# Five-engine raw Bass kernel for cross-attention adjacency plus BitLinear FFN: hand-written semaphores, weight quantisation prologue, iterative top-k threshold with a fallback, pipelined tile loop

A Trainium2 kernel in raw Bass, reviewed for correctness before it was run.

## The reference

~~~python
import numpy as np
import jax
import jax.numpy as jnp
def _softmax(x, axis=-1):
    return jax.nn.softmax(x, axis=axis)
def _gelu(x):
    return jax.nn.gelu(x, approximate=True)
def _silu(x):
    return jax.nn.silu(x)
def _sigmoid(x):
    return jax.nn.sigmoid(x)
def _layernorm(x, axis=-1, eps=1e-05):
    m = jnp.mean(x, axis=axis, keepdims=True)
    v = jnp.var(x, axis=axis, keepdims=True)
    return (x - m) / jnp.sqrt(v + eps)
def _scatter_add(tgt, idx, src, axis=0):
    return tgt.at[idx].add(src)
def _segment_sum(src, seg, n):
    return jax.ops.segment_sum(src, seg, n)
kernel_name = 'mk_xattn_ffn_d1_seqx_r4_c53b2c'
def setup_inputs(seed: int=0):
    np.random.seed(seed)
    _w = jnp.asarray
    def _rec_inputs():
        import jax
        import jax.numpy as jnp
        _rk = jax.random.key(seed)
        x = 0.5 + 0.2887 * jax.random.normal(jax.random.fold_in(_rk, 1), (4, 512, 512), jnp.float32)
        _lenS = 512 - jax.random.randint(jax.random.fold_in(_rk, 7), (4,), 0, max(1, 512 // 4) + 1, jnp.int32)
        _lenS2 = 512 - jax.random.randint(jax.random.fold_in(_rk, 8), (4,), 0, max(1, 512 // 4) + 1, jnp.int32)
        _ctx_512P = jax.random.normal(jax.random.fold_in(_rk, 11), (4, 16, 128), jnp.float32)
        _ctx_512c = jax.random.dirichlet(jax.random.fold_in(_rk, 511), 0.3 * jnp.ones((16,), jnp.float32), (4, 512))
        _ctx_512t = jnp.einsum('bsk,bkd->bsd', _ctx_512c, _ctx_512P)
        _ctx_512t = _ctx_512t * jax.lax.rsqrt(jnp.mean(jnp.square(_ctx_512t)) + 1e-12) * 0.953939
        ctx_512 = -0.000392918 + 0.999932 * (_ctx_512t + 0.3 * jax.random.normal(jax.random.fold_in(_rk, 611), (4, 512, 128), jnp.float32))
        return (x, ctx_512)
    x, ctx_512 = _rec_inputs()
    def _L0_xattn_setup():
        import jax, jax.numpy as jnp
        import numpy as np
        B, N, D = (16, 512, 128)
        H = 4
        TOP_K_RATIO = 0.3
        key = jax.random.key(seed)
        k1, k2, k3, k4 = jax.random.split(key, 4)
        h = jax.random.normal(k1, (B, N, D), dtype=jnp.float32)
        adj_raw = jax.random.uniform(k2, (B, N, N), dtype=jnp.float32)
        lim = 1.0 / np.sqrt(D)
        Wq = jax.random.uniform(k3, (D, D), minval=-lim, maxval=lim, dtype=jnp.float32)
        Wk = jax.random.uniform(k4, (D, D), minval=-lim, maxval=lim, dtype=jnp.float32)
        gamma_raw = jnp.float32(-0.85)
        return {'h': h, 'adj_raw': adj_raw, 'Wq': Wq, 'Wk': Wk, 'gamma_raw': gamma_raw}
    _L0_xattn_all = _L0_xattn_setup()
    _L0_xattn_in = {k: v for k, v in _L0_xattn_all.items() if k in ('Wq', 'Wk', 'gamma_raw')}
    del _L0_xattn_all
    def _L0_ffn_setup():
        import jax, jax.numpy as jnp
        import numpy as np
        EPS = 1e-05
        RMS_EPS = 1e-06
        def _rmsnorm(x):
            return x * jax.lax.rsqrt(jnp.mean(x * x, axis=-1, keepdims=True) + RMS_EPS)
        def _act_quant(x):
            scale = 127.0 / jnp.clip(jnp.max(jnp.abs(x), axis=-1, keepdims=True), EPS)
            q = jnp.round(jnp.clip(x * scale, -128.0, 127.0)) / scale
            return x + jax.lax.stop_gradient(q - x)
        def _weight_quant(w):
            scale = 1.0 / jnp.clip(jnp.mean(jnp.abs(w)), EPS)
            q = jnp.round(jnp.clip(w * scale, -1.0, 1.0)) / scale
            return w + jax.lax.stop_gradient(q - w)
        def _bitlinear(x, w):
            xq = _act_quant(_rmsnorm(x))
            wq = _weight_quant(w)
            return jnp.einsum('bsi,oi->bso', xq, wq)
        key = jax.random.key(seed)
        k1, k2, k3, k4 = jax.random.split(key, 4)
        B, S, D, F = (2, 512, 512, 2048)
        x = jax.random.normal(k1, (B, S, D), dtype=jnp.float32)
        w_gate = jax.random.normal(k2, (F, D), dtype=jnp.float32) * 0.02
        w_up = jax.random.normal(k3, (F, D), dtype=jnp.float32) * 0.02
        w_down = jax.random.normal(k4, (D, F), dtype=jnp.float32) * 0.02
        return {'x': x, 'w_gate': w_gate, 'w_up': w_up, 'w_down': w_down}
    _L0_ffn_all = _L0_ffn_setup()
    _L0_ffn_in = {k: v for k, v in _L0_ffn_all.items() if k in ('w_gate', 'w_up', 'w_down')}
    del _L0_ffn_all
    return {'x': x, 'ctx_512': ctx_512, 'L0_xattn_Wq': _L0_xattn_in['Wq'], 'L0_xattn_Wk': _L0_xattn_in['Wk'], 'L0_xattn_gamma_raw': _L0_xattn_in['gamma_raw'], 'L0_ffn_w_gate': _L0_ffn_in['w_gate'], 'L0_ffn_w_up': _L0_ffn_in['w_up'], 'L0_ffn_w_down': _L0_ffn_in['w_down']}
def reference(x, ctx_512, L0_xattn_Wq, L0_xattn_Wk, L0_xattn_gamma_raw, L0_ffn_w_gate, L0_ffn_w_up, L0_ffn_w_down):
    import jax
    import jax.numpy as jnp
    def _L0_xattn_ref(h, adj_raw, Wq, Wk, gamma_raw):
        import jax, jax.numpy as jnp
        import numpy as np
        B, N, D = (16, 512, 128)
        H = 4
        TOP_K_RATIO = 0.3
        b, n, dm = h.shape
        d = dm // H
        Q = (h @ Wq.T).reshape(b, n, H, d).transpose(0, 2, 1, 3)
        K = (h @ Wk.T).reshape(b, n, H, d).transpose(0, 2, 1, 3)
        sim = jnp.einsum('bhnd,bhmd->bnm', Q, K) / (jnp.sqrt(jnp.float32(d)) * H)
        k = max(1, int(n * TOP_K_RATIO))
        topk_vals = jax.lax.top_k(sim, k)[0]
        threshold = topk_vals[:, :, -1:]
        sparse_mask = (sim >= threshold).astype(sim.dtype)
        A_learned = jax.nn.sigmoid(sim) * sparse_mask
        A_learned = (A_learned + jnp.swapaxes(A_learned, -1, -2)) * 0.5
        gamma = jax.nn.sigmoid(gamma_raw)
        return (1.0 - gamma) * adj_raw + gamma * A_learned
    def _L0_ffn_ref(x, w_gate, w_up, w_down):
        import jax, jax.numpy as jnp
        import numpy as np
        EPS = 1e-05
        RMS_EPS = 1e-06
        def _rmsnorm(x):
            return x * jax.lax.rsqrt(jnp.mean(x * x, axis=-1, keepdims=True) + RMS_EPS)
        def _act_quant(x):
            scale = 127.0 / jnp.clip(jnp.max(jnp.abs(x), axis=-1, keepdims=True), EPS)
            q = jnp.round(jnp.clip(x * scale, -128.0, 127.0)) / scale
            return x + jax.lax.stop_gradient(q - x)
        def _weight_quant(w):
            scale = 1.0 / jnp.clip(jnp.mean(jnp.abs(w)), EPS)
            q = jnp.round(jnp.clip(w * scale, -1.0, 1.0)) / scale
            return w + jax.lax.stop_gradient(q - w)
        def _bitlinear(x, w):
            xq = _act_quant(_rmsnorm(x))
            wq = _weight_quant(w)
            return jnp.einsum('bsi,oi->bso', xq, wq)
        gate = jax.nn.silu(_bitlinear(x, w_gate))
        up = _bitlinear(x, w_up)
        return _bitlinear(gate * up, w_down)
    x = x + _L0_xattn_ref(ctx_512, _layernorm(x, axis=-1), L0_xattn_Wq, L0_xattn_Wk, L0_xattn_gamma_raw)
    x = x + _L0_ffn_ref(_layernorm(x, axis=-1), L0_ffn_w_gate, L0_ffn_w_up, L0_ffn_w_down)
    return x
_drawn_inputs = setup_inputs
def setup_inputs(seed=0):
    import zlib
    import numpy as np
    out = dict(_drawn_inputs(seed))
    spreads = {}
    factors = {}
    for name, (base, spread) in spreads.items():
        noise = np.random.default_rng([zlib.crc32(name.encode()), seed]).standard_normal(out[name].shape)
        drawn = base * np.exp(spread * noise) if base else spread * noise
        out[name] = jnp.asarray(drawn.astype(out[name].dtype))
    for name, factor in factors.items():
        out[name] = (out[name] * factor).astype(out[name].dtype)
    return out
~~~

## The kernel

A first version; none has passed the check yet.

The kernel computes the whole layer on one core. It forms `sim` through a folded `M = Wq^T Wk`, finds each row's 153rd largest value by a short threshold search, and adds the symmetrised masked sigmoid and the layernorm to X. The FFN then runs on integer-valued bf16 operands. The three weight matrices are scaled, rounded with a magic constant and transposed by DMA in a prologue that overlaps batch 0's attention. In the main loop the attention of batch b+1 is cut into 16 steps and interleaved with gate/up, squares, requantise and down for the 16 tiles of the FFN. If any row's count misses the 8-wide window, a bisection branch on the vector engine recomputes the exact threshold.

~~~python
from contextlib import ExitStack
import concourse.bass as bass
from concourse import mybir
P = 128
F32 = mybir.dt.float32
BF16 = mybir.dt.bfloat16
I32 = mybir.dt.int32
ALU = mybir.AluOpType
ACT = mybir.ActivationFunctionType
AX = mybir.AxisListType
RMAX = bass.bass_isa.ReduceOp.max
MAGIC = 12582912.0
BIG = 3.0e38
HEADS, TOP_K_RATIO = 4, 0.3
LN_EPS, RMS_EPS, Q_EPS = 1e-5, 1e-6, 1e-5
def build(nc, x, ctx_h, Wq, Wk, gamma_raw, w_gate, w_up, w_down, out):
    B, N, D = x.shape
    DM = ctx_h.shape[2]
    F = w_gate.shape[0]
    NT = N // P
    KD = D // P
    NU = F // 512
    KF = F // P
    TILES = B * NT
    GROUP = 2048
    K_TOP = max(1, int(N * TOP_K_RATIO))
    SIM_SCALE = 1.0 / (float(DM // HEADS) ** 0.5 * HEADS)
    AIM = K_TOP - 4.5
    START_Z = 0.525
    STEPS = (1 / 170, 1 / 250, 1 / 250, 1 / 500)
    BISECTIONS = 300
    assert NT == 4 and DM == P and NU == 4 and N == D == 512
    with ExitStack() as stack:
        def sb(name, shape, dt=F32):
            return stack.enter_context(nc.sbuf_tensor(name, shape, dt))
        def ps(name, shape, dt=F32):
            return stack.enter_context(nc.psum_tensor(name, shape, dt))
        def sem(name):
            return stack.enter_context(nc.semaphore(name))
        X = sb("X", [P, B, NT, D])
        C = sb("C", [P, B, NT, DM])
        WgT = sb("WgT", [P, F // P, KD, P], BF16)
        WuT = sb("WuT", [P, F // P, KD, P], BF16)
        WdT = sb("WdT", [P, KF, D], BF16)
        identf = sb("identf", [P, P])
        onesf = sb("onesf", [P, P])
        wqk = sb("wqk", [P, 2, DM])
        M = sb("M", [P, DM])
        iota8 = sb("iota8", [P, 8])
        halfc = sb("halfc", [P, 8])
        gam = sb("gam", [P, 8])
        wsum = sb("wsum", [P, 3, 4])
        wm = sb("wm", [P, 3])
        ws = sb("ws", [P, 3])
        S0 = sb("S0", [P, 4 * GROUP])
        S1 = sb("S1", [P, 4 * GROUP])
        wq_b = sb("wq_b", [P, 2, GROUP], BF16)
        S0b = S0[:, :].bitcast(BF16)
        hq = S0b[:, 0:2 * F].rearrange("p (a f) -> p a f", a=2)
        hqT = S0b[:, 2 * F:4 * F].rearrange("p (a k m) -> p a k m", a=2, k=KF)
        sg = S0[:, 2 * F:2 * F + 1024].rearrange("p (a f) -> p a f", a=2)
        junk_a = S0b[:, 4 * F + 2048:6 * F + 2048].rearrange("p (a f) -> p a f", a=4)
        h = S1[:, 0:2 * F].rearrange("p (a f) -> p a f", a=2)
        yh = S1[:, 2 * F:3 * F]
        hT = sb("hT", [P, 2, N])
        GT = sb("GT", [P, 2, N])
        sim = sb("sim", [P, NT, N])
        sig = sb("sig", [P, NT, N])
        mask = sb("mask", [P, N])
        below = sb("below", [P, N])
        junk_s = sb("junk_s", [P, NT, N], BF16)
        qx = sb("qx", [P, NT, D], BF16)
        xqT = sb("xqT", [P, NT, KD, P], BF16)
        bnx = sb("bnx", [P, NT, 6])
        mvx = sb("mvx", [P, NT, 2])
        bns = sb("bns", [P, NT, 6])
        mvs = sb("mvs", [P, NT, 2])
        lnc = sb("lnc", [P, 4, NT])
        srch = sb("srch", [P, 12, NT])
        sd, nthr, thr_t, sdg2, sdg3, cs, cnt, step_t, c_fin, idx, thr, ptmp = (srch[:, k, :] for k in range(12))
        m8 = sb("m8", [P, NT, 8])
        pick = sb("pick", [P, NT, 8])
        miss = sb("miss", [P, 2])
        flag = sb("flag", [P, 2])
        brk = sb("brk", [P, 8])
        xs = sb("xs", [P, 12, NT])
        sumx, nmean, ssx, amx, rs, rr, inv_x, t0_x, t1_x, qsx, xs_u1, xs_u2 = (xs[:, k, :] for k in range(12))
        gsc = sb("gsc", [P, 2, NT])
        usc = sb("usc", [P, 2, NT])
        ssh = sb("ssh", [P, 4, 2])
        am4 = sb("am4", [P, 4, NU])
        amh = sb("amh", [P, 4])
        hsc = sb("hsc", [P, 8])
        qh = sb("qh", [P, 4])
        dh = sb("dh", [P, 4])
        G = [ps(f"G{k}", [P, 512]) for k in range(2)]
        U = [ps(f"U{k}", [P, 512]) for k in range(2)]
        DN = ps("DN", [P, 512])
        AT = ps("AT", [P, 512])
        SIM = ps("SIM", [P, 512])
        TR = ps("TR", [P, 512])
        SB = [SIM, AT]
        s_small = sem("s_small")
        s_ctx = sem("s_ctx")
        s_xin = [sem(f"s_xin{k}") for k in range(B)]
        s_win = [[sem(f"s_win{w}_{g}") for g in range(4)] for w in range(3)]
        s_const = sem("s_const")
        s_wabs = sem("s_wabs")
        s_wtot = sem("s_wtot")
        s_wscale = sem("s_wscale")
        s_wy = sem("s_wy")
        s_wq = sem("s_wq")
        s_wtg = [sem(f"s_wtg{k}") for k in range(2)]
        s_m = sem("s_m")
        s_msb = sem("s_msb")
        s_gam = sem("s_gam")
        s_gamc = sem("s_gamc")
        ctxT_psum = sem("ctxT_psum")
        hT_ready = sem("hT_ready")
        gt_psum = sem("gt_psum")
        GT_ready = sem("GT_ready")
        sim_psum = sem("sim_psum")
        sim_ready = sem("sim_ready")
        sig_ready = sem("sig_ready")
        xstat = sem("xstat")
        simstat = sem("simstat")
        lncoef = sem("lncoef")
        lnx_ready = sem("lnx_ready")
        thr_act = sem("thr_act")
        thr_dve = sem("thr_dve")
        cnt_act = sem("cnt_act")
        miss_ready = sem("miss_ready")
        flag_ready = sem("flag_ready")
        a_ready = sem("a_ready")
        w_ready = sem("w_ready")
        aT_psum = sem("aT_psum")
        x1_ready = sem("x1_ready")
        xc_ready = sem("xc_ready")
        ssx_ready = sem("ssx_ready")
        amx_ready = sem("amx_ready")
        xcoef = sem("xcoef")
        yx_ready = sem("yx_ready")
        qx_ready = sem("qx_ready")
        xqT_ready = [sem(f"xqT_ready{k}") for k in range(NT)]
        g_psum = sem("g_psum")
        u_psum = sem("u_psum")
        silu_done = sem("silu_done")
        mul_done = sem("mul_done")
        ssh_ready = sem("ssh_ready")
        amh_ready = sem("amh_ready")
        hcoef = sem("hcoef")
        yh_ready = sem("yh_ready")
        hq_ready = sem("hq_ready")
        hqT_ready = [sem(f"hqT_ready{k}") for k in range(2)]
        down_psum = sem("down_psum")
        final_done = sem("final_done")
        s_out = sem("s_out")
        STAGE = [S0, S1, S0]
        block = stack.enter_context(nc.Block())
        @block.sync
        def _(sp):
            sp.dma_start(C[:, :, :, :], ctx_h.rearrange("b (t p) d -> p b t d", p=P)).then_inc(s_ctx, 16)
            sp.dma_start(wqk[:, 0, :], Wq).then_inc(s_small, 16)
            sp.dma_start(wqk[:, 1, :], Wk).then_inc(s_small, 16)
            sp.dma_start(gam[:, 0:1], gamma_raw.to_broadcast([P, 1])).then_inc(s_small, 16)
            sp.dma_start(X[:, 0], x[0].rearrange("(t p) d -> p t d", p=P)).then_inc(s_xin[0], 16)
            for w, src in ((0, w_gate), (1, w_up)):
                for g in range(4):
                    sp.dma_start(STAGE[w][:, g * GROUP:(g + 1) * GROUP].rearrange("p (c d) -> p c d", d=D),
                                 src[g * 512:(g + 1) * 512, :].rearrange("(c p) d -> p c d", p=P)
                                 ).then_inc(s_win[w][g], 16)
            for k in range(1, B):
                sp.dma_start(X[:, k], x[k].rearrange("(t p) d -> p t d", p=P)).then_inc(s_xin[k], 16)
            n = 0
            for w, dst in ((0, WgT), (1, WuT), (2, None)):
                for g in range(4):
                    sp.wait_ge(s_wq, n + 1)
                    if n >= 1:
                        sp.wait_ge(s_wtg[(n - 1) % 2], 16 * ((n - 1) // 2 + 1))
                    if w < 2:
                        o = dst[:, 4 * g:4 * g + 4].rearrange("p c k m -> p (c k) m")
                    else:
                        o = WdT[:, :, g * P:(g + 1) * P]
                    sp.dma_start_transpose(o, wq_b[:, n % 2, :]).then_inc(s_wtg[n % 2], 16)
                    if w == 0:
                        sp.dma_start(S0[:, g * GROUP:(g + 1) * GROUP],
                                     w_down[g * P:(g + 1) * P, :]).then_inc(s_win[2][g], 16)
                    n += 1
            def xq(a):
                for j in range(NT):
                    sp.wait_ge(qx_ready, NT * a + j + 1)
                    if a:
                        sp.wait_ge(u_psum, NU * (NT * (a - 1) + j + 1))
                    sp.dma_start_transpose(xqT[:, j], qx[:, j, :]).then_inc(xqT_ready[j], 16)
            def store(i):
                sp.wait_ge(final_done, i + 1)
                b, t = divmod(i, NT)
                sp.dma_start(out[b, t * P:(t + 1) * P, :], X[:, b, t, :]).then_inc(s_out, 16)
            xq(0)
            for i in range(TILES):
                if i % NT == NT - 1 and i + 1 < TILES:
                    xq(i // NT + 1)
                sp.wait_ge(hq_ready, i + 1)
                if i >= 2:
                    sp.wait_ge(down_psum, i - 1)
                sp.dma_start_transpose(hqT[:, i % 2], hq[:, i % 2, :]).then_inc(hqT_ready[i % 2], 16)
                if i >= 2:
                    store(i - 2)
            store(TILES - 2)
            store(TILES - 1)
            sp.wait_ge(s_out, 16 * TILES)
        @block.tensor
        def _(pe):
            def pre(a):
                if a:
                    pe.wait_ge(sim_ready, NT * a)
                for j in range(NT):
                    last = nc.tensor.transpose(AT[:, j * P:(j + 1) * P], C[:, a, j, :], identf[:, :])
                last.then_inc(ctxT_psum, 1)
            def pre_g(a):
                pe.wait_ge(hT_ready, a + 1)
                nc.tensor.matmul(AT[:, :], M[:, :], hT[:, a % 2, :], start=True, stop=True).then_inc(gt_psum, 1)
            def sims(a, js):
                for j in js:
                    if j == js[0]:
                        pe.wait_ge(GT_ready, a + 1)
                    if j >= 2:
                        pe.wait_ge(sim_ready, NT * a + j - 1)
                    elif a:
                        pe.wait_ge(sim_ready, NT * a)
                    nc.tensor.matmul(SB[j % 2][:, :], GT[:, a % 2, j * P:(j + 1) * P], hT[:, a % 2, :],
                                     start=True, stop=True).then_inc(sim_psum, 1)
            def a_transposes(a):
                pe.wait_ge(a_ready, NT * a + NT)
                for j in range(NT):
                    if NT * a + j:
                        pe.wait_ge(x1_ready, NT * a + j)
                    for s in range(NT):
                        last = nc.tensor.transpose(TR[:, s * P:(s + 1) * P], sig[:, s, j * P:(j + 1) * P], identf[:, :])
                    last.then_inc(aT_psum, 1)
            def attn(a, s):
                if s == 0:
                    sims(a, (0, 1))
                if s == 1:
                    sims(a, (2, 3))
                if s == 8 and a + 1 < B:
                    pre(a + 1)
                if s == 9 and a + 1 < B:
                    pre_g(a + 1)
                if s == 14:
                    a_transposes(a)
            def gate_up(i, n):
                b, t = divmod(i, NT)
                u = NU * i + n
                if n == 0:
                    pe.wait_ge(xqT_ready[t], 16 * (b + 1))
                if u >= 2:
                    pe.wait_ge(silu_done, u - 1)
                for k in range(KD):
                    last = nc.tensor.matmul(G[u % 2][:, :], xqT[:, t, k, :], WgT[:, 4 * n:4 * n + 4, k, :],
                                            start=(k == 0), stop=(k == KD - 1))
                last.then_inc(g_psum, 1)
                if u >= 2:
                    pe.wait_ge(mul_done, u - 1)
                for k in range(KD):
                    last = nc.tensor.matmul(U[u % 2][:, :], xqT[:, t, k, :], WuT[:, 4 * n:4 * n + 4, k, :],
                                            start=(k == 0), stop=(k == KD - 1))
                last.then_inc(u_psum, 1)
            def down(i):
                pe.wait_ge(hqT_ready[i % 2], 16 * (i // 2 + 1))
                if i:
                    pe.wait_ge(final_done, i)
                for k in range(KF):
                    last = nc.tensor.matmul(DN[:, :], hqT[:, i % 2, k, :], WdT[:, k, :],
                                            start=(k == 0), stop=(k == KF - 1))
                last.then_inc(down_psum, 1)
            pe.wait_ge(s_small, 48)
            pe.wait_ge(s_const, 5)
            nc.tensor.matmul(TR[:, 0:DM], wqk[:, 0, :], wqk[:, 1, :], start=True, stop=True).then_inc(s_m, 1)
            pe.wait_ge(s_ctx, 16)
            pre(0)
            pe.wait_ge(s_msb, 1)
            pre_g(0)
            sims(0, (0, 1))
            sims(0, (2, 3))
            for w in range(3):
                if w == 2:
                    for s in range(2, 14):
                        attn(0, s)
                pe.wait_ge(s_wabs, 4 * (w + 1))
                if w:
                    pe.wait_ge(s_wscale, w)
                nc.tensor.matmul(DN[:, 0:4], onesf[:, :], wsum[:, w, :], start=True, stop=True).then_inc(s_wtot, 1)
            attn(0, 14)
            pe.wait_ge(s_wtg[0], 16 * 6)
            pe.wait_ge(s_wtg[1], 16 * 6)
            for i in range(TILES):
                b, t = divmod(i, NT)
                for n in range(NU):
                    gate_up(i, n)
                    if n == 1 and i >= 2:
                        down(i - 2)
                    if b + 1 < B:
                        attn(b + 1, NU * t + n)
            down(TILES - 2)
            down(TILES - 1)
        @block.scalar
        def _(act):
            A = nc.scalar.activation
            def evac_hT(a):
                act.wait_ge(ctxT_psum, a + 1)
                A(hT[:, a % 2, :], AT[:, :], ACT.Copy).then_inc(hT_ready, 1)
            def evac_GT(a):
                act.wait_ge(gt_psum, a + 1)
                A(GT[:, a % 2, :], AT[:, :], ACT.Copy).then_inc(GT_ready, 1)
            def sims(a, js):
                for j in js:
                    act.wait_ge(sim_psum, NT * a + j + 1)
                    if a:
                        act.wait_ge(qx_ready, NT * (a - 1) + j + 1)
                        act.wait_ge(aT_psum, NT * a)
                        act.wait_ge(w_ready, NT * a)
                    A(sim[:, j, :], SB[j % 2][:, :], ACT.Copy)
                    A(sig[:, j, :], SB[j % 2][:, :], ACT.Tanh, scale=0.5).then_inc(sim_ready, 1)
            def counts(a, r, js):
                for j in js:
                    if j == js[0]:
                        act.wait_ge(thr_act, 2 * a + r + 1)
                    A(junk_s[:, j, :], sim[:, j, :], ACT.Sign, bias=nthr[:, j:j + 1],
                      accum_out=cs[:, j:j + 1]).then_inc(cnt_act, 1)
            def lnx(a, js):
                act.wait_ge(lncoef, a + 1)
                for j in js:
                    A(X[:, a, j, :], X[:, a, j, :], ACT.Identity, bias=lnc[:, 2, j:j + 1],
                      scale=lnc[:, 1, j:j + 1]).then_inc(lnx_ready, 1)
            def x_squares(a):
                for j in range(NT):
                    act.wait_ge(xc_ready, NT * a + j + 1)
                    A(junk_s[:, j, :], sim[:, j, :], ACT.Square, accum_out=ssx[:, j:j + 1]).then_inc(ssx_ready, 1)
            def x_scale(a):
                act.wait_ge(xcoef, a + 1)
                act.wait_ge(amx_ready, NT * a + NT)
                for j in range(NT):
                    A(sim[:, j, :], sim[:, j, :], ACT.Identity, bias=halfc[:, 3:4],
                      scale=qsx[:, j:j + 1]).then_inc(yx_ready, 1)
            def attn(a, s):
                if s < 2:
                    sims(a, (2 * s, 2 * s + 1))
                elif s in (3, 4):
                    counts(a, 0, (2 * (s - 3), 2 * (s - 3) + 1))
                elif s in (5, 6):
                    counts(a, 1, (2 * (s - 5), 2 * (s - 5) + 1))
                elif s in (7, 8):
                    lnx(a, (2 * (s - 7), 2 * (s - 7) + 1))
                elif s == 9 and a + 1 < B:
                    evac_hT(a + 1)
                elif s == 10 and a + 1 < B:
                    evac_GT(a + 1)
                elif s == 15:
                    x_squares(a)
                    x_scale(a)
            def silu(i, n):
                b, t = divmod(i, NT)
                u = NU * i + n
                act.wait_ge(g_psum, u + 1)
                if n == 0:
                    act.wait_ge(xcoef, b + 1)
                if u >= 2:
                    act.wait_ge(mul_done, u - 1)
                A(sg[:, u % 2, :], G[u % 2][:, :], ACT.Silu, scale=gsc[:, b % 2, t:t + 1]).then_inc(silu_done, 1)
            def squares(i, half):
                act.wait_ge(mul_done, NU * i + 2 * half + 2)
                if i >= 4 and half == 0:
                    act.wait_ge(hcoef, i - 3)
                A(junk_a[:, 2 * (i % 2) + half, :], h[:, i % 2, half * 1024:(half + 1) * 1024], ACT.Square,
                  accum_out=ssh[:, i % 4, half:half + 1]).then_inc(ssh_ready, 1)
            def scale_h(i):
                act.wait_ge(hcoef, i + 1)
                if i:
                    act.wait_ge(hq_ready, i)
                A(yh, h[:, i % 2, :], ACT.Identity, bias=halfc[:, 3:4],
                  scale=qh[:, i % 4:i % 4 + 1]).then_inc(yh_ready, 1)
            def w_abs(w):
                for g in range(4):
                    act.wait_ge(s_win[w][g], 16)
                    A(wabs_out(g), STAGE[w][:, g * GROUP:(g + 1) * GROUP], ACT.Abs,
                      accum_out=wsum[:, w, g:g + 1]).then_inc(s_wabs, 1)
            def wabs_out(g):
                return WdT[:, 4 * g:4 * g + 4, :].rearrange("p k d -> p (k d)")
            def w_scale(w):
                act.wait_ge(s_wscale, w + 1)
                for g in range(4):
                    seg = STAGE[w][:, g * GROUP:(g + 1) * GROUP]
                    A(seg, seg, ACT.Identity, bias=halfc[:, 3:4], scale=ws[:, w:w + 1]).then_inc(s_wy, 1)
            act.wait_ge(s_small, 48)
            A(gam[:, 1:2], gam[:, 0:1], ACT.Tanh, scale=0.5).then_inc(s_gam, 1)
            act.wait_ge(s_m, 1)
            A(M[:, :], TR[:, 0:DM], ACT.Copy, scale=SIM_SCALE).then_inc(s_msb, 1)
            evac_hT(0)
            evac_GT(0)
            attn(0, 0)
            attn(0, 1)
            act.wait_ge(s_const, 5)
            w_abs(0)
            w_scale(0)
            attn(0, 3)
            attn(0, 4)
            w_abs(1)
            attn(0, 5)
            attn(0, 6)
            w_scale(1)
            attn(0, 7)
            attn(0, 8)
            attn(0, 9)
            attn(0, 10)
            w_abs(2)
            w_scale(2)
            attn(0, 15)
            for i in range(TILES):
                b, t = divmod(i, NT)
                for n in range(NU):
                    silu(i, n)
                    if n == 0 and i:
                        squares(i - 1, 1)
                    if n == 2:
                        squares(i, 0)
                        if i:
                            scale_h(i - 1)
                    if b + 1 < B:
                        attn(b + 1, NU * t + n)
            squares(TILES - 1, 1)
            scale_h(TILES - 1)
        @block.vector
        def _(dve):
            V = nc.vector
            def sim_stats(a, js):
                for j in js:
                    dve.wait_ge(sim_ready, NT * a + j + 1)
                    V.bn_stats(bns[:, j, :], sim[:, j, :])
                dve.drain()
                for j in js:
                    last = V.bn_aggr(mvs[:, j, :], bns[:, j, :])
                last.then_inc(simstat, 1)
            def x_stats(a, js):
                if js[0] == 0:
                    dve.wait_ge(s_xin[a], 16)
                for j in js:
                    V.bn_stats(bnx[:, j, :], X[:, a, j, :])
                dve.drain()
                for j in js:
                    last = V.bn_aggr(mvx[:, j, :], bnx[:, j, :])
                last.then_inc(xstat, 1)
            def counts(a, r, js):
                for j in js:
                    V.tensor_scalar(mask[:, :], sim[:, j, :], thr_t[:, j:j + 1], None, ALU.is_ge, ALU.add,
                                    accum_out=cnt[:, j:j + 1])
                    dve.drain()
            def update(r):
                V.scalar_tensor_tensor(step_t, cnt, AIM, (sdg2, sdg3)[r - 2], ALU.subtract, ALU.mult)
                dve.drain()
                V.tensor_tensor(thr_t, thr_t, step_t, ALU.add)
                dve.drain()
            def rank8(j, t_col):
                V.tensor_scalar(mask[:, :], sim[:, j, :], t_col, None, ALU.is_ge, ALU.add,
                                accum_out=c_fin[:, j:j + 1])
                dve.drain()
                V.scalar_tensor_tensor(below[:, :], mask[:, :], -BIG, sim[:, j, :], ALU.mult, ALU.add)
                dve.drain()
                V.max(m8[:, j, :], below[:, :])
            def note_misses(a):
                V.tensor_scalar(idx, c_fin, AIM, None, ALU.subtract)
                dve.drain()
                V.tensor_reduce(miss[:, 0:1], idx, AX.X, ALU.max, apply_absolute_value=True)
                dve.drain()
                V.tensor_scalar(miss[:, 1:2], miss[:, 0:1], 4.0, None, ALU.is_gt).then_inc(miss_ready, 1)
            def threshold(a):
                V.tensor_scalar(idx, c_fin, -1.0, float(K_TOP - 1), ALU.mult, ALU.add)
                dve.drain()
                V.tensor_scalar(idx, idx, 0.0, 7.0, ALU.max, ALU.min)
                dve.drain()
                for j in range(NT):
                    V.scalar_tensor_tensor(pick[:, j, :], iota8[:, :], idx[:, j:j + 1], m8[:, j, :],
                                           ALU.is_equal, ALU.mult)
                dve.drain()
                V.tensor_reduce(thr, pick[:, :, :], AX.X, ALU.add)
                dve.drain()
            def masked(a):
                for j in range(NT):
                    dve.wait_ge(sig_ready, NT * a + j + 1)
                    V.scalar_tensor_tensor(sig[:, j, :], sim[:, j, :], thr[:, j:j + 1], sig[:, j, :],
                                           ALU.is_ge, ALU.mult).then_inc(a_ready, 1)
            def x1(a):
                for j in range(NT):
                    dve.wait_ge(w_ready, NT * a + j + 1)
                    dve.wait_ge(aT_psum, NT * a + j + 1)
                    V.scalar_tensor_tensor(X[:, a, j, :], TR[:, :], 1.0, X[:, a, j, :], ALU.mult, ALU.add,
                                           accum_out=sumx[:, j:j + 1]).then_inc(x1_ready, 1)
            def x_absmax(a):
                for j in range(NT):
                    dve.wait_ge(xc_ready, NT * a + j + 1)
                    V.tensor_reduce(amx[:, j:j + 1], sim[:, j, :], AX.X, ALU.max,
                                    apply_absolute_value=True).then_inc(amx_ready, 1)
            def attn(a, s):
                if s in (1, 2):
                    sim_stats(a, (2 * s - 2, 2 * s - 1))
                elif s in (3, 4):
                    x_stats(a, (2 * s - 6, 2 * s - 5))
                elif s in (7, 8):
                    if s == 7:
                        dve.wait_ge(thr_dve, a + 1)
                    counts(a, 2, (2 * s - 14, 2 * s - 13))
                    if s == 8:
                        update(2)
                elif s in (9, 10):
                    counts(a, 3, (2 * s - 18, 2 * s - 17))
                    if s == 10:
                        update(3)
                elif s in (11, 12):
                    for j in (2 * s - 22, 2 * s - 21):
                        rank8(j, thr_t[:, j:j + 1])
                    if s == 12:
                        dve.drain()
                        note_misses(a)
                elif s == 13:
                    general_path(a)
                    threshold(a)
                    masked(a)
                elif s == 14:
                    x1(a)
                elif s == 15:
                    x_absmax(a)
            def general_path(a):
                dve.wait_ge(flag_ready, a + 1)
                missed = dve.value_load(flag[0:1, 0:1].bitcast(I32))
                lo, hi, mid, c, up, dl, dr = (brk[:, k:k + 1] for k in range(7))
                with dve.If(missed != 0):
                    for j in range(NT):
                        V.tensor_reduce(lo, sim[:, j, :], AX.X, ALU.min)
                        V.tensor_reduce(hi, sim[:, j, :], AX.X, ALU.max)
                        V.tensor_reduce(dl, sim[:, j, :], AX.X, ALU.max, apply_absolute_value=True)
                        dve.drain()
                        V.tensor_scalar(dl, dl, 1e-6, 1e-37, ALU.mult, ALU.add)
                        dve.drain()
                        V.tensor_tensor(hi, dl, hi, ALU.add)
                        dve.drain()
                        with dve.Fori(0, BISECTIONS):
                            V.tensor_scalar(dl, lo, 0.5, None, ALU.mult)
                            dve.drain()
                            V.scalar_tensor_tensor(mid, hi, 0.5, dl, ALU.mult, ALU.add)
                            dve.drain()
                            V.tensor_scalar(mask[:, :], sim[:, j, :], mid, None, ALU.is_ge, ALU.add, accum_out=c)
                            dve.drain()
                            V.tensor_scalar(up, c, float(K_TOP), None, ALU.is_ge)
                            V.tensor_scalar(dr, c, float(K_TOP), None, ALU.is_lt)
                            dve.drain()
                            V.copy_predicated(lo, up.bitcast(I32), mid)
                            V.copy_predicated(hi, dr.bitcast(I32), mid)
                            dve.drain()
                        rank8(j, hi)
                        dve.drain()
            def mul(i, n):
                u = NU * i + n
                dve.wait_ge(silu_done, u + 1)
                dve.wait_ge(u_psum, u + 1)
                if n == 0 and i >= 2:
                    dve.wait_ge(yh_ready, i - 1)
                seg = h[:, i % 2, n * 512:(n + 1) * 512]
                V.tensor_tensor(seg, U[u % 2][:, :], sg[:, u % 2, :], ALU.mult).then_inc(mul_done, 1)
                dve.drain()
                V.tensor_reduce(am4[:, i % 4, n:n + 1], seg, AX.X, ALU.max, apply_absolute_value=True)
                if n == NU - 1:
                    dve.drain()
                    if i >= 4:
                        dve.wait_ge(hcoef, i - 3)
                    V.tensor_reduce(amh[:, i % 4:i % 4 + 1], am4[:, i % 4, :], AX.X, ALU.max).then_inc(amh_ready, 1)
            def final(i):
                b, t = divmod(i, NT)
                dve.wait_ge(down_psum, i + 1)
                dve.wait_ge(hcoef, i + 1)
                V.scalar_tensor_tensor(X[:, b, t, :], DN[:, :], dh[:, i % 4:i % 4 + 1], X[:, b, t, :],
                                       ALU.mult, ALU.add).then_inc(final_done, 1)
            def w_scale(w):
                dve.wait_ge(s_wtot, w + 1)
                V.tensor_reduce(wm[:, w:w + 1], DN[:, 0:4], AX.X, ALU.add)
                dve.drain()
                V.tensor_scalar(wm[:, w:w + 1], wm[:, w:w + 1], 1.0 / (F * D), Q_EPS, ALU.mult, ALU.max)
                dve.drain()
                V.reciprocal(ws[:, w:w + 1], wm[:, w:w + 1]).then_inc(s_wscale, 1)
            def w_quant(w):
                for g in range(4):
                    n = 4 * w + g
                    dve.wait_ge(s_wy, n + 1)
                    if n >= 2:
                        dve.wait_ge(s_wtg[n % 2], 16 * (n // 2))
                    V.tensor_scalar(wq_b[:, n % 2, :], STAGE[w][:, g * GROUP:(g + 1) * GROUP], -MAGIC, 1.0,
                                    ALU.add, ALU.min)
                    dve.drain()
                    V.tensor_scalar(wq_b[:, n % 2, :], wq_b[:, n % 2, :], -1.0, None, ALU.max).then_inc(s_wq, 1)
            attn(0, 1)
            attn(0, 2)
            attn(0, 3)
            attn(0, 4)
            w_scale(0)
            w_quant(0)
            w_scale(1)
            attn(0, 7)
            attn(0, 8)
            w_quant(1)
            for s in range(9, 13):
                attn(0, s)
            w_scale(2)
            attn(0, 13)
            attn(0, 14)
            w_quant(2)
            attn(0, 15)
            for i in range(TILES):
                b, t = divmod(i, NT)
                for n in range(NU):
                    mul(i, n)
                    if n == 2 and i >= 2:
                        final(i - 2)
                    if b + 1 < B:
                        attn(b + 1, NU * t + n)
            final(TILES - 2)
            final(TILES - 1)
        @block.gpsimd
        def _(pool):
            G_ = nc.gpsimd
            rsq, root, recip = halfc[:, 0:1], halfc[:, 1:2], halfc[:, 2:3]
            def bc(col, n):
                return col.to_broadcast([P, n])
            G_.memset(identf[:, :], 0.0)
            G_.memset(onesf[:, :], 1.0).then_inc(s_const, 1)
            for k, v in enumerate((-0.5, 0.5, -1.0, MAGIC)):
                G_.memset(halfc[:, k:k + 1], v)
            for k in range(8):
                G_.memset(iota8[:, k:k + 1], float(k))
            pool.drain()
            G_.affine_select(out=identf[:, :], in_=identf[:, :], compare_op=ALU.not_equal, fill=1.0,
                             base=0, pattern=[[-1, P]], channel_multiplier=1).then_inc(s_const, 4)
            pool.wait_ge(s_gam, 1)
            G_.tensor_scalar(gam[:, 2:3], gam[:, 1:2], 0.125, 0.125, ALU.mult, ALU.add)
            G_.tensor_scalar(gam[:, 3:4], gam[:, 1:2], -0.5, 0.5, ALU.mult, ALU.add)
            pool.drain()
            def sigmoids(a, js):
                for j in js:
                    pool.wait_ge(sim_ready, NT * a + j + 1)
                    G_.tensor_scalar(sig[:, j, :], sig[:, j, :], gam[:, 2:3], gam[:, 2:3],
                                     ALU.mult, ALU.add).then_inc(sig_ready, 1)
            def first_threshold(a):
                pool.wait_ge(simstat, 2 * a + 2)
                G_.tensor_tensor(sd, mvs[:, :, 1], bc(root, NT), ALU.pow)
                pool.drain()
                G_.tensor_scalar(ptmp, sd, -START_Z, 0.0, ALU.mult, ALU.add)
                G_.tensor_scalar(sdg2, sd, STEPS[2], 0.0, ALU.mult, ALU.add)
                G_.tensor_scalar(sdg3, sd, STEPS[3], 0.0, ALU.mult, ALU.add)
                pool.drain()
                G_.tensor_tensor(nthr, ptmp, mvs[:, :, 0], ALU.subtract).then_inc(thr_act, 1)
            def update(a, r):
                pool.wait_ge(cnt_act, NT * (2 * a + r) + NT)
                g = STEPS[r] / 2
                G_.tensor_scalar(ptmp, cs, N - 2 * AIM, g, ALU.add, ALU.mult)
                pool.drain()
                G_.tensor_tensor(ptmp, ptmp, sd, ALU.mult)
                pool.drain()
                last = G_.tensor_tensor(nthr, nthr, ptmp, ALU.subtract)
                if r == 0:
                    last.then_inc(thr_act, 1)
                else:
                    pool.drain()
                    G_.tensor_scalar(thr_t, nthr, -1.0, 0.0, ALU.mult, ALU.add).then_inc(thr_dve, 1)
            def ln_coef(a):
                pool.wait_ge(xstat, 2 * a + 2)
                G_.tensor_scalar(lnc[:, 3, :], mvx[:, :, 1], LN_EPS, 1.0, ALU.add, ALU.mult)
                pool.drain()
                G_.tensor_tensor(lnc[:, 0, :], lnc[:, 3, :], bc(rsq, NT), ALU.pow)
                pool.drain()
                G_.tensor_scalar(lnc[:, 3, :], lnc[:, 0, :], gam[:, 3:4], 0.0, ALU.mult, ALU.add)
                pool.drain()
                G_.tensor_scalar(lnc[:, 1, :], lnc[:, 3, :], 1.0, 1.0, ALU.mult, ALU.add)
                G_.tensor_tensor(lnc[:, 2, :], lnc[:, 3, :], mvx[:, :, 0], ALU.mult)
                pool.drain()
                G_.tensor_scalar(lnc[:, 2, :], lnc[:, 2, :], -1.0, 0.0, ALU.mult, ALU.add).then_inc(lncoef, 1)
            def add_a(a):
                for j in range(NT):
                    pool.wait_ge(lnx_ready, NT * a + j + 1)
                    pool.wait_ge(a_ready, NT * a + j + 1)
                    G_.tensor_tensor(X[:, a, j, :], X[:, a, j, :], sig[:, j, :], ALU.add).then_inc(w_ready, 1)
            def centre(a):
                for j in range(NT):
                    pool.wait_ge(x1_ready, NT * a + j + 1)
                    G_.tensor_scalar(nmean[:, j:j + 1], sumx[:, j:j + 1], -1.0 / D, 0.0, ALU.mult, ALU.add)
                    pool.drain()
                    G_.tensor_scalar(sim[:, j, :], X[:, a, j, :], nmean[:, j:j + 1], 1.0,
                                     ALU.add, ALU.mult).then_inc(xc_ready, 1)
            def x_coef(a):
                pool.wait_ge(ssx_ready, NT * a + NT)
                pool.wait_ge(amx_ready, NT * a + NT)
                G_.tensor_scalar(t0_x, ssx, 1.0 / D, 0.0, ALU.mult, ALU.add)
                pool.drain()
                G_.tensor_scalar(t1_x, t0_x, LN_EPS, 1.0, ALU.add, ALU.mult)
                pool.drain()
                G_.tensor_tensor(rs, t1_x, bc(rsq, NT), ALU.pow)
                pool.drain()
                G_.tensor_tensor(xs_u1, rs, rs, ALU.mult)
                pool.drain()
                G_.tensor_tensor(xs_u1, xs_u1, t0_x, ALU.mult)
                pool.drain()
                G_.tensor_scalar(xs_u1, xs_u1, RMS_EPS, 1.0, ALU.add, ALU.mult)
                pool.drain()
                G_.tensor_tensor(xs_u2, xs_u1, bc(rsq, NT), ALU.pow)
                pool.drain()
                G_.tensor_tensor(rr, rs, xs_u2, ALU.mult)
                pool.drain()
                G_.tensor_tensor(t1_x, rr, amx, ALU.mult)
                pool.drain()
                G_.tensor_scalar(t1_x, t1_x, Q_EPS, None, ALU.max)
                pool.drain()
                G_.tensor_tensor(inv_x, t1_x, bc(recip, NT), ALU.pow)
                G_.tensor_scalar(xs_u1, t1_x, 1.0 / 127.0, 0.0, ALU.mult, ALU.add)
                pool.drain()
                G_.tensor_tensor(xs_u2, rr, inv_x, ALU.mult)
                if a >= 2:
                    pool.wait_ge(hcoef, NT * (a - 1))
                    pool.wait_ge(silu_done, NU * NT * (a - 1))
                G_.tensor_scalar(gsc[:, a % 2, :], xs_u1, wm[:, 0:1], 0.0, ALU.mult, ALU.add)
                G_.tensor_scalar(usc[:, a % 2, :], xs_u1, wm[:, 1:2], 0.0, ALU.mult, ALU.add)
                pool.drain()
                G_.tensor_scalar(qsx, xs_u2, 127.0, 0.0, ALU.mult, ALU.add).then_inc(xcoef, 1)
            def x_round(a):
                for j in range(NT):
                    pool.wait_ge(yx_ready, NT * a + j + 1)
                    if a:
                        pool.wait_ge(xqT_ready[j], 16 * a)
                    G_.tensor_scalar(qx[:, j, :], sim[:, j, :], -MAGIC, 1.0, ALU.add, ALU.mult).then_inc(qx_ready, 1)
            def any_miss(a):
                pool.wait_ge(miss_ready, a + 1)
                G_.partition_all_reduce(flag[:, 0:1], miss[:, 1:2], P, RMAX).then_inc(flag_ready, 1)
            def attn(a, s):
                if s == 1:
                    sigmoids(a, (0, 1))
                elif s == 2:
                    sigmoids(a, (2, 3))
                    first_threshold(a)
                elif s == 4:
                    update(a, 0)
                elif s == 5:
                    ln_coef(a)
                elif s == 6:
                    update(a, 1)
                elif s == 12:
                    any_miss(a)
                elif s == 13:
                    add_a(a)
                elif s == 14:
                    centre(a)
                elif s == 15:
                    x_coef(a)
                    x_round(a)
            def h_coef(i):
                b, t = divmod(i, NT)
                c = i % 4
                su = usc[:, b % 2, t:t + 1]
                k = [hsc[:, n:n + 1] for n in range(8)]
                pool.wait_ge(ssh_ready, 2 * i + 2)
                pool.wait_ge(amh_ready, i + 1)
                G_.tensor_tensor(k[0], ssh[:, c, 0:1], ssh[:, c, 1:2], ALU.add)
                pool.drain()
                G_.tensor_scalar(k[1], k[0], su, su, ALU.mult, ALU.mult)
                G_.tensor_tensor(k[5], amh[:, c:c + 1], su, ALU.mult)
                pool.drain()
                G_.tensor_scalar(k[2], k[1], 1.0 / F, RMS_EPS, ALU.mult, ALU.add)
                pool.drain()
                G_.tensor_tensor(k[3], k[2], rsq, ALU.pow)
                pool.drain()
                G_.tensor_tensor(k[6], k[5], k[3], ALU.mult)
                G_.tensor_tensor(k[4], k[3], su, ALU.mult)
                pool.drain()
                G_.tensor_scalar(k[6], k[6], Q_EPS, None, ALU.max)
                pool.drain()
                G_.tensor_tensor(k[7], k[6], recip, ALU.pow)
                if i >= 4:
                    pool.wait_ge(final_done, i - 3)
                G_.tensor_scalar(dh[:, c:c + 1], k[6], 1.0 / 127.0, wm[:, 2:3], ALU.mult, ALU.mult)
                pool.drain()
                G_.tensor_scalar(qh[:, c:c + 1], k[7], k[4], 127.0, ALU.mult, ALU.mult).then_inc(hcoef, 1)
            def h_round(i):
                pool.wait_ge(yh_ready, i + 1)
                if i >= 2:
                    pool.wait_ge(hqT_ready[i % 2], 16 * (i // 2))
                G_.tensor_scalar(hq[:, i % 2, :], yh, -MAGIC, 1.0, ALU.add, ALU.mult).then_inc(hq_ready, 1)
            for s in range(13):
                attn(0, s)
            attn(0, 13)
            attn(0, 14)
            pool.wait_ge(s_wscale, 3)
            attn(0, 15)
            for i in range(TILES):
                b, t = divmod(i, NT)
                for n in range(NU):
                    if n == 1 and i:
                        h_coef(i - 1)
                    if n == 2 and i:
                        h_round(i - 1)
                    if b + 1 < B:
                        attn(b + 1, NU * t + n)
            h_coef(TILES - 1)
            h_round(TILES - 1)
_INS = ["x", "ctx_512", "L0_xattn_Wq", "L0_xattn_Wk", "L0_xattn_gamma_raw", "L0_ffn_w_gate", "L0_ffn_w_up",
        "L0_ffn_w_down"]
def kernel(**inputs):
    import numpy as _np
    import concourse.bacc as _bacc
    from concourse import mybir as _mybir
    from concourse.bass_utils import run_bass_kernel_spmd as _run
    nc = _bacc.Bacc("TRN2", target_bir_lowering=False, num_devices=1)
    arrays, args = {}, []
    for name in _INS:
        a = _np.ascontiguousarray(inputs[name])
        if a.ndim == 0:
            a = a.reshape(1, 1)
        arrays[f"in_{name}"] = a
        args.append(nc.dram_tensor(f"in_{name}", a.shape, _mybir.dt.from_np(a.dtype), kind="ExternalInput").ap())
    shape = arrays["in_x"].shape
    args.append(nc.dram_tensor("out_0", shape, _mybir.dt.float32, kind="ExternalOutput").ap())
    build(nc, *args)
    r = _run(nc, [arrays], core_ids=[0])
    return r.results[0]["out_0"]
~~~

## The check

The check is the build for the chip, then a run in the instruction-level simulator with its race detector on. The run must end, and the outputs must be finite and agree with the reference within bounds. The ways it can end:

A. it passes
B. a data race: two accesses to the same memory (SBUF, PSUM or DRAM) that nothing orders, a PSUM bank conflict among them
C. a semaphore race: a wait that different increments can meet, or an increment or clear that is not ordered with a wait and can change what the wait sees
D. deadlock or hang: instructions wait on each other for ever, whether the build finds the cycle, the simulator stops, or the run times out
E. NaN or inf turns up in an output or on the way
F. wrong values: finite, but they differ from the reference by more than the check allows
G. a read of memory that was never written or still holds another tile's data, or an access out of bounds
H. the build refuses the kernel: no space, an operand or instruction that the hardware rules do not allow, or a check of the builder such as low-precision accumulation
I. the chip stops the program with an error

## The review, before the run

**Space.** The large tensors take about 202.5 KiB per partition (X 32, weights 48, S0 and S1 64) and the small ones about 1.4 KiB. That is under the roughly 208 KiB usable that the Trainium skill's SBUF page gives. PSUM is exactly eight banks. In S0, `hq` takes bytes 0–8191, `hqT` up to 16383, `sg` up to 20479 and `junk_a` up to 28671, so they are disjoint.

**Staging reuse.** `w_down` lands in S0 only after `sp.wait_ge(s_wq, n + 1)`, so the gate group has been read. The main loop's S0 views start after PE waits `16 * 6` on both `s_wtg`. Each gets six transposes, n = 0..11 alternating, so all quantiser reads are behind. `WdT` serves as ACT junk in `w_abs`, and its real transposes follow `s_wq` 9, which follows `w_scale(2)`. Safe.

**PSUM banks.**
- AT is shared by transposes, GT and odd sims. `pre` waits `sim_ready, NT * a`, `pre_g` waits `hT_ready`, and sims wait `GT_ready`. At j=3 the wait is `NT*a+2`, which covers j=1.
- TR is guarded by `x1_ready`.
- DN is guarded by `s_wscale` in the prologue, then by `final_done, i`.
- G and U use `silu_done` and `mul_done` at `u - 1`.

**Main-loop buffers.**
- `h[i%2]` is rewritten after `yh_ready, i - 1`.
- `yh` waits `hq_ready, i`, and `hq` waits `hqT_ready[i % 2], 16 * (i // 2)`.
- `hqT` waits `down_psum, i - 1`.
- `xqT[j]` waits `u_psum, NU * (NT * (a - 1) + j + 1)`.
- `sim` and `sig` are rewritten after `qx_ready`, `aT_psum` and `w_ready`.
- The four-deep `ssh`, `amh`, `qh` and `dh` are ordered by `hcoef`, `yh_ready` and `final_done`.

**Same-engine hazards.** DVE and Pool read-after-writes have a `drain()` between them. `ptmp` is overwritten at the start of `update(a, 0)` without a local drain, but the `thr_act`/`cnt_act` loop orders it. ACT junk overwrites are ordered through `thr_act`, `xc_ready`, `s_wscale` or `hcoef` chains.

**Semaphores.** Each has one incrementing engine or queue. `s_small` (48) and `s_out` (256) are waited only at their full totals. `s_const` is 1+4 and waited at 5. Transposes sharing an `s_wtg`, `hqT_ready` or `xqT_ready` semaphore never overlap.

**Deadlock.** The tightest point is i=3.
- SP sits in `xq(1)` until `x_round(1)` at step 15, but `hqT` for i=2 is already issued.
- `down(1)` and `final(1)` therefore proceed.
- PE's `a_transposes` and DVE `x1` alternate tile by tile within step 14, each tile's transposes waiting for the `x1` of the tile before; `x1` also needs `add_a`, from an earlier step.
- `gate_up(4,0)` then gets `xqT_ready[0]` = 32.

The prologue chain `s_wabs`→`s_wtot`→`s_wscale`→`s_wy`→`s_wq` also closes.

**Numerics.** K is 153 and AIM is 148.5. Counts 145..152 give `idx` 7..0, and any other count exceeds 4.0 and sets the flag. `-BIG` plus sim stays finite. The bisection keeps count(lo) ≥ 153 > count(hi), and `rank8(j, hi)` then picks the exact value. `gam[:, 2]` is gamma/4, multiplied by (1+tanh), which gives gamma/2·sigmoid. `1.5·2^23` rounds half to even. Integer sums stay under 2^24 (2048·127 = 260k). Reassociating through M can move a near-tie, at well under one expected row.

**Uninitialised reads.** No read column of `gam`, `halfc`, `miss` or `flag` is unwritten.

**Least trust.** Builder acceptance is the weakest area:
- `gamma_raw.to_broadcast([P, 1])`: `ascontiguousarray` turns the scalar into shape (1,), so the `reshape(1, 1)` branch never runs.
- `then_inc(s_const, 4)` on a compute instruction.
- `ALU.pow` in Pool `tensor_tensor`.
- `accum_out` on `scalar_tensor_tensor`.
- The `value_load`/`If`/`Fori` branch, which runs only when a row misses.

No line shown refutes any of these, and the synchronisation around them closes.

Chances: A 0.52, B 0.08, C 0.03, D 0.05, E 0.03, F 0.09, G 0.03, H 0.16, I 0.01.

Forecast: A

## The result

The version passed the check.

## Why

The build accepted the kernel, the simulated run ended with the race detector on, and the outputs were finite and within bounds. No earlier try and no run with a part left out is shown, so the reasons below come from reading the code.

**SP order at a batch boundary.** In SP's loop, `xq(i // NT + 1)` stands before `sp.wait_ge(hq_ready, i + 1)`. At i=3, SP therefore issues batch 1's `xqT` transposes before it waits for `hq_ready` 4.
- That fourth increment needs `scale_h(3)`, hence `h_coef(3)`, hence `ssh_ready` 8 from `squares(3, 1)`.
- In ACT's code, `silu(4, 0)` comes before `squares(3, 1)` and waits for `g_psum` 17.
- That comes from `gate_up(4, 0)`, whose first wait is `xqT_ready[0]` at 32, which `xq(1)` supplies.

With the two SP lines swapped, SP would wait for Pool, Pool for ACT, ACT for PE and PE for SP. That swap was not run.

**Shared PSUM banks.** AT carries the context transposes, the GT product and the odd sims.
- `pre` waits `sim_ready, NT * a`, `pre_g` waits `hT_ready, a + 1`, and sims wait `GT_ready, a + 1`.
- For j=3, `pe.wait_ge(sim_ready, NT * a + j - 1)` asks for 4a+2, the evacuation of j=1. One less would let the matmul overwrite AT while ACT still read it.
- DN passes from the weight sums to `down(0)`. One link is PE's wait for `16 * 6` on both `s_wtg`: the last transposes follow `w_quant(2)`, which follows `w_scale(2)`'s read of DN on the same engine.

**Staging memory used again.** S0 holds `w_gate`, then `w_down`, then the FFN views.
- The `w_down` load for segment g comes after `sp.wait_ge(s_wq, n + 1)`, so the gate segment has been quantised.
- `WdT` is scratch for `w_abs`. Its transposes start after `s_wq` 9, which is behind `s_wscale` 3 and so behind all twelve `s_wabs` increments.

**DMA semaphores.** The four loads of each weight have their own `s_win`. `s_small` and `s_out` are waited only at their totals, 48 and 256. Transposes sharing a parity semaphore are serialised: `h_round(i)` waits `hqT_ready[i % 2], 16 * (i // 2)` before transpose i can be requested. A wait for 16 on `s_small` could have been met by parts of different loads.

**Threshold window.** The wanted rank is 153 and AIM is 148.5. Counts 145 to 152 differ from AIM by at most 3.5 and give `idx` 7 to 0. Counts 144 and 153 differ by 4.5 and exceed the 4.0 limit. An AIM of `K_TOP - 4` would put 144, 145, 152 and 153 at 5, 4, 3 and 4, so 153 would pass unflagged, be clamped to index 0 and give the 154th value.

**Rounding.** ACT writes x·scale + 12582912 in fp32, and Pool or DVE subtracts it. The results are small integers, exact in bf16, and the largest down-projection sum is about 260,000, under 2^24.

**Not settled.** No output shows whether any row missed the window, so it is unknown whether the bisection body ran. The margin to the error bound, the race detector's view of that body and the run time are not shown either.

## On a chip

The Trainium skill's page "ScalarE: Activation LUTs" describes the activation functions as table approximations with per-function error budgets, and here Tanh and Silu feed values that are later rounded to integers (the top-k comparison itself reads `sim`, an ACT Copy). Nothing shown is a chip run, so agreement within bounds on a chip is not run.

## The review in hindsight

The forecast was right. The deciding step was following SP at i=3 and finding that "`hqT` for i=2 is already issued" and that `gate_up(4,0)` then gets `xqT_ready[0]` = 32; together with the bank and buffer counts, this left builder acceptance as the main doubt. The build accepted every form on that list, so the 0.16 on H was caution about facts that the printed code could not settle.

Two statements were loose. The review says "The `value_load`/`If`/`Fori` branch, which runs only when a row misses". Only the body of the `If` depends on a miss: `general_path(a)` waits on `flag_ready` and executes `dve.value_load(flag[0:1, 0:1].bitcast(I32))` in every batch.

For DN, "guarded by `s_wscale` in the prologue, then by `final_done, i`" skips the hand-over. The third weight sum has no later `s_wscale` wait on PE, and `down(0)` has no `final_done` wait because of `if i:`. One line that closes the gap is the wait for `16 * 6` on both `s_wtg`; `down(0)`'s wait on `hqT_ready[0]`, which lies behind DVE's `mul`, orders it as well. The review cites that line for S0 but not for DN.

## What to carry to other kernels

When one in-order queue serves two stages of a pipeline, write its waits in order at the batch boundary and follow each back through the other engines' program order; here the place of `xq` before the `hq_ready` wait keeps a four-engine cycle from closing. When a buffer or bank passes from a prologue to a main loop, find the wait that covers the hand-over itself, since the first trip often skips the loop's own guard. Give each DMA in flight its own semaphore, or wait only for the total: the Trainium skill's page "DMA: Bandwidth & Descriptors" says that increments of two transfers sharing one can meet a wait before the first has landed.
